# A change to a kernel

A Trainium2 kernel in Tile for eight cores. Each change is traced through the code before it is run; then its result is given, and at the end why.

## The inputs

From the reference program:

~~~python
kernel_name = 'mk_macaron_d1_jaxref_r8_60652c'
_drawn_inputs = setup_float32
def setup_float32(seed: int=0):
    np.random.seed(seed)
    _w = jnp.asarray
    def _L0_attn_setup():
        import jax, jax.numpy as jnp
        import numpy as np
        B, S, D = (4, 256, 128)
        key = jax.random.key(0)
        k1, k2, k3, k4 = jax.random.split(key, 4)
        x = jax.random.normal(k1, (B, S, D), dtype=jnp.float32)
        Qw = jax.random.normal(k2, (D, D), dtype=jnp.float32) / 40
        Kw = jax.random.normal(k3, (D, D), dtype=jnp.float32) / 40
        Vw = jax.random.normal(k4, (D, D), dtype=jnp.float32) / 40
        return {'x': x, 'Qw': Qw, 'Kw': Kw, 'Vw': Vw}
    _L0_attn_in = _L0_attn_setup()
    def _L0_ffn_setup():
        import jax, jax.numpy as jnp
        import numpy as np
        B, S, D, H, E = (2, 256, 128, 512, 8)
        key = jax.random.key(0)
        k0, k1, k2, k3 = jax.random.split(key, 4)
        x = jax.random.normal(k0, (B, S, D), dtype=jnp.float32)
        router_w = jax.random.normal(k1, (E, D), dtype=jnp.float32) * 0.02
        w1 = jax.random.normal(k2, (E, D, H), dtype=jnp.float32) * 0.02
        w2 = jax.random.normal(k3, (E, H, D), dtype=jnp.float32) * 0.02
        return {'x': x, 'router_w': router_w, 'w1': w1, 'w2': w2}
    _L0_ffn_in = _L0_ffn_setup()
    _d = {'L0_attn_x': _L0_attn_in['x'], 'L0_attn_Qw': _L0_attn_in['Qw'], 'L0_attn_Kw': _L0_attn_in['Kw'], 'L0_attn_Vw': _L0_attn_in['Vw'], 'L0_ffn_router_w': _L0_ffn_in['router_w'], 'L0_ffn_w1': _L0_ffn_in['w1'], 'L0_ffn_w2': _L0_ffn_in['w2']}
    _x0 = _d['L0_attn_x']
    _d['L0_attn_x'] = jax.random.normal(jax.random.fold_in(jax.random.key(0), 1), (4, 512, 128), dtype=_x0.dtype)
    del _x0
    return _d
def setup_float32(seed=0):
    import zlib
    import numpy as np
    out = dict(_drawn_inputs(seed))
    spreads = {}
    factors = {'L0_attn_Qw': 8.0, 'L0_attn_Kw': 8.0}
    for name, (base, spread) in spreads.items():
        noise = np.random.default_rng([zlib.crc32(name.encode()), seed]).standard_normal(out[name].shape)
        drawn = base * np.exp(spread * noise) if base else spread * noise
        out[name] = jnp.asarray(drawn.astype(out[name].dtype))
    for name, factor in factors.items():
        out[name] = (out[name] * factor).astype(out[name].dtype)
    return out
def setup_inputs():
    return {k: jnp.asarray(v).astype(jnp.bfloat16) for k, v in setup_float32(0).items()}
~~~

## The kernel

This version passes the check below.

~~~python
import contextlib
import concourse.bass as bass
import concourse.tile as tile
from concourse import mybir
from concourse.libnrt import PhysicalAddress, get_dma_mask_from_physical, logical_to_physical_core_id
BF = mybir.dt.bfloat16
F32 = mybir.dt.float32
U32 = mybir.dt.uint32
ALU = mybir.AluOpType
ACTF = mybir.ActivationFunctionType
AX = mybir.AxisListType
ET = mybir.EngineType
NEG = -1.0e30
E_ = 8
STEP = 0.54
def input_shard_spec():
    return {"L0_attn_x": (("core_a", "core_b"), None, None)}
def route(arm, rank):
    log = arm.logical - arm.logical % 8 + rank
    phys = logical_to_physical_core_id(log, arm.node_id_4)
    dst = PhysicalAddress.from_phys(phys, node_id=arm.node_id_4)
    return dict(pid=dst.pnc, routing_id=dst.rid,
                dma_engine_mask=get_dma_mask_from_physical(int(arm) % 128, phys))
def kernel(tc, ins, outs):
    nc = tc.nc
    out = outs[0]
    x, qw, kw, vw = (ins[k] for k in ("L0_attn_x", "L0_attn_Qw", "L0_attn_Kw", "L0_attn_Vw"))
    rw, w1, w2 = (ins[k] for k in ("L0_ffn_router_w", "L0_ffn_w1", "L0_ffn_w2"))
    with contextlib.ExitStack() as st:
        const = st.enter_context(tc.tile_pool(name="const", bufs=1))
        work = st.enter_context(tc.tile_pool(name="work", bufs=2))
        hpool = st.enter_context(tc.tile_pool(name="hpool", bufs=4))
        ph = st.enter_context(tc.tile_pool(name="ph", bufs=3, space=bass.MemoryType.PSUM))
        py = st.enter_context(tc.tile_pool(name="py", bufs=2, space=bass.MemoryType.PSUM))
        pt = st.enter_context(tc.tile_pool(name="pt", bufs=3, space=bass.MemoryType.PSUM))
        def ct(shape, dt, name):
            return const.tile(shape, dt, name=name)
        xt = ct([128, 2, 2, 128], BF, "xt")
        rwt = ct([8, 128], BF, "rwt")
        qkv = ct([128, 3, 128], BF, "qkv")
        w1t = [ct([128, 512], BF, f"w1_{e}") for e in range(E_)]
        w2t = [ct([128, 4, 128], BF, f"w2_{e}") for e in range(E_)]
        ident = ct([128, 128], BF, "ident")
        mhalf = ct([128, 2], F32, "mhalf")
        iot = ct([128, 8], F32, "iot")
        ones = ct([128, 128], BF, "ones")
        mk = ct([128, 2, 128], BF, "mk")
        mkT = ct([128, 2, 128], BF, "mkT")
        pm = ct([128, 2, 128], BF, "pm")
        V = ct([128, 4, 129], BF, "V")
        rwT = ct([128, 8], BF, "rwT")
        Mt = ct([128, 128], BF, "Mt")
        qkT = ct([128, 2, 128], BF, "qkT")
        x1 = ct([128, 2, 128], F32, "x1")
        x2 = ct([128, 2, 128], F32, "x2")
        xT1 = ct([128, 2, 128], BF, "xT1")
        xT3 = ct([128, 2, 128], BF, "xT3")
        qT = ct([128, 2, 128], BF, "qT")
        own = [ct([128, 128], BF, f"own{t}") for t in range(2)]
        prr = [ct([128, 128], BF, f"prr{t}") for t in range(2)]
        allo = [ct([128, 8, 128], BF, f"allo{t}") for t in range(2)]
        wu = ct([128, 1], F32, "wu")
        for t in range(2):
            nc.vector.memset(allo[t][:], 0.0)
        with tc.collective(replica_groups=[list(range(8))],
                           shared_outs=[prr[0][:], prr[1][:], allo[0][:], allo[1][:]], sems=4) as cc, \
                tc.manual_schedule(engines={ET.PE, ET.Activation, ET.DVE, ET.Pool, ET.SP}):
            nc.sync.dma_start(out=xt[:].rearrange("p t h d -> p t (h d)"),
                              in_=x[:, :, :].rearrange("b (t p h) d -> p (b t) (h d)", t=2, h=2))
            nc.scalar.dma_start(out=w1t[0][:], in_=w1[0, :, :])
            nc.scalar.dma_start(out=rwt[:], in_=rw[:, :])
            nc.sync.dma_start(out=w2t[0][:], in_=w2[0, :, :].rearrange("(p c) d -> p c d", c=4))
            for e in range(1, E_):
                nc.sync.dma_start(out=w1t[e][:], in_=w1[e, :, :])
                nc.sync.dma_start(out=w2t[e][:], in_=w2[e, :, :].rearrange("(p c) d -> p c d", c=4))
                if e == 5:
                    for i, w in enumerate((qw, kw, vw)):
                        nc.sync.dma_start(out=qkv[:, i, :], in_=w[:, :])
            vpid = nc.vector.partition_id()
            hv = nc.vector.snap(vpid % 2)
            nc.gpsimd.memset(ident[:], 0.0)
            nc.gpsimd.memset(mhalf[:], -0.5)
            nc.gpsimd.affine_select(out=ident[:], in_=ident[:], compare_op=ALU.not_equal, fill=1.0, base=0,
                                    pattern=[[-1, 128]], channel_multiplier=1)
            nc.gpsimd.iota(out=iot[:], pattern=[[1, 8]], base=0, channel_multiplier=0,
                           allow_small_or_imprecise_dtypes=True)
            nc.scalar.activation(out=wu[:], in_=mhalf[:, 0:1], func=ACTF.Gelu)
            def late_consts():
                nc.gpsimd.memset(ones[:], 1.0)
                nc.gpsimd.memset(V[:, :, 128:129], 1.0)
                for m, s in ((mk, 1), (mkT, -1)):
                    nc.gpsimd.memset(m[:], 0.0)
                    for i in range(2):
                        nc.gpsimd.affine_select(out=m[:, i, :], in_=m[:, i, :], compare_op=ALU.is_ge, fill=NEG,
                                                base=i - 1, pattern=[[-s, 128]], channel_multiplier=s)
            def rw_transpose():
                rps = pt.tile([128, 8], BF, name="rps", tag="pt")
                nc.tensor.transpose(rps[:], rwt[:], ident[:8, :8])
                nc.vector.tensor_copy(out=rwT[:], in_=rps[:])
            events = []
            def at(t, fn):
                events.append((t, len(events), fn))
            def ln(T, src, dst, after=None):
                c = {}
                def a():
                    c["mv"] = work.tile([128, 2], F32, name="mv")
                    c["rstd"] = work.tile([128, 1], F32, name="rstd")
                    bs = work.tile([128, 6], F32, name="bs")
                    nc.vector.bn_stats(out=bs[:], in_=src)
                    nc.vector.bn_aggr(out=c["mv"][:], in_=bs[:])
                    nc.vector.tensor_scalar(out=c["rstd"][:], in0=c["mv"][:, 1:2], scalar1=1e-5, scalar2=None,
                                            op0=ALU.add)
                def b():
                    nc.gpsimd.tensor_tensor(out=c["rstd"][:], in0=c["rstd"][:], in1=mhalf[:, 0:1], op=ALU.pow)
                def d():
                    c["xn"] = work.tile([128, 128], BF, name="xn")
                    nc.vector.tensor_scalar(out=c["xn"][:], in0=src, scalar1=c["mv"][:, 0:1], scalar2=c["rstd"][:],
                                            op0=ALU.subtract, op1=ALU.mult)
                def e():
                    c["tp"] = pt.tile([128, 128], BF, name="tp", tag="pt")
                    nc.tensor.transpose(c["tp"][:], c["xn"][:], ident[:])
                def f():
                    nc.vector.tensor_copy(out=dst, in_=c["tp"][:])
                at(T, a)
                at(T + 0.45, b)
                at(T + 1.05, d)
                at(T + 1.35, e)
                at(T + 1.5, f)
                return T + 1.75
            def router(T, xT, cw):
                c = {}
                def mm():
                    c["lp"] = pt.tile([128, 8], F32, name="lp", tag="pt")
                    nc.tensor.matmul(c["lp"][:], lhsT=xT, rhs=rwT[:], start=True, stop=True)
                def top():
                    for n, sh, dt in (("mx", 8, F32), ("ix", 8, U32), ("ixf", 2, F32), ("lg", 8, F32), ("th", 8, F32),
                                      ("ps", 8, F32), ("z", 1, F32), ("s", 1, F32), ("ck", 2, F32)):
                        c[n] = work.tile([128, sh], dt, name=n)
                    c["oh"] = work.tile([128, 2, 8], F32, name="oh")
                    nc.vector.tensor_copy(out=c["lg"][:], in_=c["lp"][:])
                    nc.vector.max(out=c["mx"][:], in_=c["lg"][:])
                    nc.vector.tensor_scalar(out=c["th"][:], in0=c["mx"][:], scalar1=c["mx"][:, 0:1], scalar2=None,
                                            op0=ALU.subtract)
                def tanh():
                    nc.scalar.activation(out=c["th"][:], in_=c["th"][:], func=ACTF.Tanh, scale=0.5)
                def idx():
                    nc.vector.max_index(out=c["ix"][:], in_max=c["mx"][:], in_values=c["lg"][:])
                    nc.vector.tensor_copy(out=c["ixf"][:], in_=c["ix"][:, 0:2])
                def fin():
                    th, ps, z, s, ck, oh = (c[n] for n in ("th", "ps", "z", "s", "ck", "oh"))
                    nc.vector.tensor_scalar(out=ps[:], in0=th[:], scalar1=-1.0, scalar2=1.0, op0=ALU.mult, op1=ALU.add)
                    nc.vector.reciprocal(out=ps[:], in_=ps[:])
                    nc.vector.scalar_tensor_tensor(out=ps[:], in0=th[:], scalar=1.0, in1=ps[:], op0=ALU.add,
                                                   op1=ALU.mult)
                    nc.vector.tensor_reduce(out=z[:], in_=ps[:], axis=AX.X, op=ALU.add)
                    nc.vector.tensor_tensor(out=s[:], in0=ps[:, 0:1], in1=ps[:, 1:2], op=ALU.add)
                    nc.vector.scalar_tensor_tensor(out=s[:], in0=z[:], scalar=1e-9, in1=s[:], op0=ALU.mult,
                                                   op1=ALU.add)
                    nc.vector.reciprocal(out=s[:], in_=s[:])
                    nc.vector.tensor_scalar(out=ck[:], in0=ps[:, 0:2], scalar1=s[:], scalar2=0.5, op0=ALU.mult,
                                            op1=ALU.mult)
                    for k in range(2):
                        nc.vector.tensor_scalar(out=oh[:, k, :], in0=iot[:], scalar1=c["ixf"][:, k:k + 1],
                                                scalar2=ck[:, k:k + 1], op0=ALU.is_equal, op1=ALU.mult)
                    nc.vector.tensor_tensor(out=cw[:], in0=oh[:, 0, :], in1=oh[:, 1, :], op=ALU.add)
                at(T, mm)
                at(T + 0.15, top)
                at(T + 0.6, tanh)
                at(T + 0.65, idx)
                at(T + 1.0, fin)
                return T + 2.6
            class Piece:
                def __init__(self, src, xT, cw, res):
                    self.src, self.xT, self.cw, self.res = src, xT, cw, res
                    self.acc, self.y, self.hT = src, None, {}
                def head(self, e):
                    h = ph.tile([128, 4, 128], F32, name="h", tag="ph")
                    for c in range(4):
                        nc.tensor.matmul(h[:, c, :], lhsT=w1t[e][:].rearrange("d (m c) -> d c m", c=4)[:, c, :],
                                         rhs=self.xT, start=True, stop=True)
                    hT = hpool.tile([128, 4, 128], BF, name="hT")
                    nc.scalar.activation(out=hT[:], in_=h[:], func=ACTF.Gelu)
                    self.hT[e] = hT
                def tail(self, e):
                    if e % 2 == 0:
                        self.y = py.tile([128, 2, 128], F32, name="y", tag="py")
                    hT = self.hT.pop(e)
                    y = self.y
                    for c in range(4):
                        nc.tensor.matmul(y[:, e % 2, :], lhsT=hT[:, c, :], rhs=w2t[e][:, c, :],
                                         start=(c == 0), stop=(c == 3))
                    if e % 2:
                        for k in (e - 1, e):
                            if k == E_ - 1:
                                nacc = self.res
                            else:
                                nt = work.tile([128, 128], F32, name="acc", tag="acc", bufs=4)
                                nacc = nt[:]
                            nc.vector.scalar_tensor_tensor(out=nacc, in0=y[:, k % 2, :], scalar=self.cw[:, k:k + 1],
                                                           in1=self.acc, op0=ALU.mult, op1=ALU.add)
                            self.acc = nacc
            def ffn(T, steps, step=STEP, lag=2):
                end = {}
                for i, (p, e) in enumerate(steps):
                    at(T + i * step, lambda p=p, e=e: p.head(e))
                    at(T + (i + lag) * step + 0.01, lambda p=p, e=e: p.tail(e))
                    end[p] = T + (i + lag) * step + 1.0
                return end
            def exchange(t):
                for arm in tc.SwitchCoreId([ET.Pool], n=256):
                    r = route(arm, (arm.logical % 8) ^ 1)
                    cc.remote_dma(prr[t][:], own[t][:], remote_sem=cc.sems[t], **r)
                    cc.wait_inc(cc.sems[t], bin(r["dma_engine_mask"]).count("1"), acquire=[prr[t][:]])
            def gather(t):
                for arm in tc.SwitchCoreId([ET.Pool], n=256):
                    rank = arm.logical % 8
                    if rank:
                        cc.remote_dma(allo[t][:, rank, :], allo[t][:, 0, :], remote_sem=cc.sems[2 + t],
                                      **route(arm, 0))
                    else:
                        n = 0
                        for r in range(1, 8):
                            src = logical_to_physical_core_id(arm.logical + r, arm.node_id_4)
                            n += bin(get_dma_mask_from_physical(src, int(arm) % 128)).count("1")
                        cc.wait_inc(cc.sems[2 + t], n, acquire=[allo[t][:]])
                ov = out[:, :, :].rearrange("b (t p h) d -> t p b (h d)", t=2, h=2)[t]
                nc.sync.dma_start(out=ov, in_=allo[t][:].rearrange("p (b h) d -> p b (h d)", h=2))
            def build_M():
                qps = pt.tile([128, 2, 128], BF, name="qps", tag="pt")
                for i in range(2):
                    nc.tensor.transpose(qps[:, i, :], qkv[:, i, :], ident[:])
                nc.vector.tensor_copy(out=qkT[:], in_=qps[:])
                mps = pt.tile([128, 128], F32, name="mps", tag="pt")
                nc.tensor.matmul(mps[:], lhsT=qkT[:, 0, :], rhs=qkT[:, 1, :], start=True, stop=True)
                nc.vector.tensor_scalar(out=Mt[:], in0=mps[:], scalar1=float(128 ** -0.5), scalar2=None, op0=ALU.mult)
            def peer_masks():
                nc.vector.tensor_copy(out=pm[:, 0, :], in_=mk[:, bass.ds(hv, 1), :])
                nc.vector.tensor_copy(out=pm[:, 1, :], in_=mkT[:, bass.ds(hv, 1), :])
            def attn(T, t, xfer):
                c = {}
                ks = [(own[0], mk[:, 1, :], mkT[:, 1, :]), (prr[0], pm[:, 0, :], pm[:, 1, :])]
                if t:
                    ks = [(own[0], None, None), (prr[0], None, None)] + \
                         [(own[1], mk[:, 1, :], mkT[:, 1, :]), (prr[1], pm[:, 0, :], pm[:, 1, :])]
                n = len(ks)
                q = qT[:, t, :]
                def scores(i):
                    key, m, _ = ks[i]
                    nc.tensor.matmul(c["S"][:, i, :], lhsT=q, rhs=key[:], start=True, stop=m is None)
                    if m is not None:
                        nc.tensor.matmul(c["S"][:, i, :], lhsT=ident[:], rhs=m, start=False, stop=True)
                def scoresT(i):
                    key, _, mT = ks[i]
                    nc.tensor.matmul(c["ST"][:, i, :], lhsT=key[:], rhs=q, start=(i == 0), stop=False)
                    if mT is not None:
                        nc.tensor.matmul(c["ST"][:, i, :], lhsT=ident[:], rhs=mT, start=False, stop=False)
                def value(i):
                    c["v"] = pt.tile([128, 128], F32, name="vp", tag="pt")
                    nc.tensor.matmul(c["v"][:], lhsT=ks[i][0][:], rhs=qkv[:, 2, :], start=True, stop=True)
                    nc.vector.tensor_copy(out=V[:, i, 0:128], in_=c["v"][:])
                def p1():
                    c["q"] = pt.tile([128, 128], F32, name="qp", tag="pt")
                    nc.tensor.matmul(c["q"][:], lhsT=Mt[:], rhs=own[t][:], start=True, stop=True)
                    nc.vector.tensor_copy(out=q, in_=c["q"][:])
                    value(n - 2)
                def p2():
                    c["S"] = pt.tile([128, n, 128], F32, name="S", tag="pt")
                    c["ST"] = pt.tile([128, n, 128], F32, name="ST", tag="pt")
                    for i in range(n - 1):
                        scores(i)
                        scoresT(i)
                def p3():
                    scores(n - 1)
                    scoresT(n - 1)
                    nm = work.tile([128, 1], F32, name="nm")
                    dg = work.tile([128, 128], BF, name="dg")
                    nc.vector.tensor_reduce(out=nm[:], in_=c["S"][:].rearrange("p a b -> p (a b)"), axis=AX.X,
                                            op=ALU.max, negate=True)
                    nc.vector.tensor_scalar(out=dg[:], in0=ident[:], scalar1=nm[:], scalar2=None, op0=ALU.mult)
                    c["dg"] = dg
                    value(n - 1)
                def p4():
                    nc.tensor.matmul(c["ST"][:], lhsT=ones[:],
                                     rhs=c["dg"][:].unsqueeze(1).to_broadcast([128, n, 128]), start=False, stop=True)
                    c["PT"] = work.tile([128, n, 128], BF, name=f"PT{t}")
                    nc.scalar.activation(out=c["PT"][:], in_=c["ST"][:], func=ACTF.Exp)
                def p5():
                    o = pt.tile([128, 129], F32, name="o", tag="pt")
                    for i in range(n):
                        nc.tensor.matmul(o[:], lhsT=c["PT"][:, i, :], rhs=V[:, i, :], start=(i == 0),
                                         stop=(i == n - 1))
                    rl = work.tile([128, 1], F32, name="rl")
                    nc.vector.reciprocal(out=rl[:], in_=o[:, 128:129])
                    nc.vector.scalar_tensor_tensor(out=x2[:, t, :], in0=o[:, 0:128], scalar=rl[:], in1=x1[:, t, :],
                                                   op0=ALU.mult, op1=ALU.add)
                at(T, lambda: exchange(t))
                at(T + 0.05, p1)
                at(T + 0.4, p2)
                at(T + xfer, p3)
                at(T + xfer + 0.95 + 0.3 * t, p4)
                at(T + xfer + 1.5 + 0.5 * t, p5)
                return T + xfer + 2.2 + 0.5 * t
            def chain(T, t, cw):
                T = ln(T, x1[:, t, :], own[t][:])
                T = attn(T, t, 1.4)
                T = ln(T, x2[:, t, :], xT3[:, t, :])
                router(T + 0.02, xT3[:, t, :], cw)
                return T
            cw1 = [ct([128, 8], F32, f"cw1_{t}") for t in range(2)]
            cw3 = [ct([128, 8], F32, f"cw3_{t}") for t in range(2)]
            xsrc = [xt[:, t, bass.ds(hv, 1), :].rearrange("p a d -> p (a d)") for t in range(2)]
            A1 = Piece(xsrc[0], xT1[:, 0, :], cw1[0], x1[:, 0, :])
            B1 = Piece(xsrc[1], xT1[:, 1, :], cw1[1], x1[:, 1, :])
            A2 = Piece(x2[:, 0, :], xT3[:, 0, :], cw3[0], allo[0][:, 0, :])
            B2 = Piece(x2[:, 1, :], xT3[:, 1, :], cw3[1], allo[1][:, 0, :])
            T0 = 2.3
            at(0.0, rw_transpose)
            Ta = ln(T0, xsrc[0], xT1[:, 0, :])
            router(Ta + 0.02, xT1[:, 0, :], cw1[0])
            Tb = ln(T0 + 0.6, xsrc[1], xT1[:, 1, :])
            at(Ta, late_consts)
            router(Ta + 2.4, xT1[:, 1, :], cw1[1])
            at(Ta + 2.9, peer_masks)
            s1 = [(A1, 0), (A1, 1), (B1, 0), (A1, 2), (A1, 3), (B1, 1), (A1, 4), (A1, 5), (B1, 2), (A1, 6), (A1, 7)] + \
                 [(B1, e) for e in range(3, 8)]
            end = ffn(Ta + 0.05, s1)
            at(Ta + 10 * STEP, build_M)
            Ta = chain(end[A1], 0, cw3[0])
            Tb = chain(end[B1], 1, cw3[1])
            end = ffn(Ta, [(A2, e) for e in range(8)] + [(B2, e) for e in range(8)])
            at(end[A2], lambda: gather(0))
            at(end[B2], lambda: gather(1))
            for _, _, fn in sorted(events, key=lambda v: v[:2]):
                fn()
~~~

## The check

Each version is built for the chip and then run in the instruction-level simulator with its race detector on. The run must end, and the outputs must be finite and agree with the reference within bounds. A version can fail by a data race, a semaphore race, a deadlock, NaN or inf, wrong values, a read of memory that it has not written, or a refusal by the build. The simulator fills memory that was never written with NaN and refuses most reads of bytes that still belong to an earlier tile. Tile gives a tile its slot at its first write; tiles of one tag take their slots in the order in which the code first writes them, while other ready work may be reordered; a deadlock over slots is found when the kernel is built.

## Change 1, to the kernel above

~~~diff
--- before.py
+++ after.py
@@ -12,7 +12,8 @@
 ET = mybir.EngineType
 NEG = -1.0e30
 E_ = 8
-STEP = 0.54
+STEP = 0.5
+GROUPS = ((0, 2), (2, 4), (4, 6), (6, 7), (7, 8))
 def input_shard_spec():
     return {"L0_attn_x": (("core_a", "core_b"), None, None)}
 def route(arm, rank):
@@ -31,8 +32,7 @@
         work = st.enter_context(tc.tile_pool(name="work", bufs=2))
         hpool = st.enter_context(tc.tile_pool(name="hpool", bufs=4))
         ph = st.enter_context(tc.tile_pool(name="ph", bufs=3, space=bass.MemoryType.PSUM))
-        py = st.enter_context(tc.tile_pool(name="py", bufs=2, space=bass.MemoryType.PSUM))
-        pt = st.enter_context(tc.tile_pool(name="pt", bufs=3, space=bass.MemoryType.PSUM))
+        pt = st.enter_context(tc.tile_pool(name="pt", bufs=5, space=bass.MemoryType.PSUM))
         def ct(shape, dt, name):
             return const.tile(shape, dt, name=name)
         xt = ct([128, 2, 2, 128], BF, "xt")
@@ -73,9 +73,8 @@
             for e in range(1, E_):
                 nc.sync.dma_start(out=w1t[e][:], in_=w1[e, :, :])
                 nc.sync.dma_start(out=w2t[e][:], in_=w2[e, :, :].rearrange("(p c) d -> p c d", c=4))
-                if e == 5:
-                    for i, w in enumerate((qw, kw, vw)):
-                        nc.sync.dma_start(out=qkv[:, i, :], in_=w[:, :])
+            for i, w in enumerate((qw, kw, vw)):
+                nc.sync.dma_start(out=qkv[:, i, :], in_=w[:, :])
             vpid = nc.vector.partition_id()
             hv = nc.vector.snap(vpid % 2)
             nc.gpsimd.memset(ident[:], 0.0)
@@ -85,6 +84,10 @@
             nc.gpsimd.iota(out=iot[:], pattern=[[1, 8]], base=0, channel_multiplier=0,
                            allow_small_or_imprecise_dtypes=True)
             nc.scalar.activation(out=wu[:], in_=mhalf[:, 0:1], func=ACTF.Gelu)
+            def router_consts():
+                for i in range(2):
+                    nc.gpsimd.memset(rr[i][:, 8:9], -4.0)
+                    nc.gpsimd.memset(uu[i][:, 0:1], 0.5)
             def late_consts():
                 nc.gpsimd.memset(ones[:], 1.0)
                 nc.gpsimd.memset(V[:, :, 128:129], 1.0)
@@ -122,57 +125,71 @@
                 def f():
                     nc.vector.tensor_copy(out=dst, in_=c["tp"][:])
                 at(T, a)
-                at(T + 0.45, b)
-                at(T + 1.05, d)
-                at(T + 1.35, e)
-                at(T + 1.5, f)
-                return T + 1.75
-            def router(T, xT, cw):
-                c = {}
-                def mm():
+                at(T + 0.7, b)
+                at(T + 1.3, d)
+                at(T + 1.7, e)
+                at(T + 1.9, f)
+                return T + 2.2
+            rr = [ct([128, 9], F32, f"rr{i}") for i in range(2)]
+            uu = [ct([128, 2], F32, f"uu{i}") for i in range(2)]
+            def router(T, t, xT, cw):
+                cs = dict(xT=xT, cw=cw, r=rr[t], u=uu[t])
+                def mm(c):
                     c["lp"] = pt.tile([128, 8], F32, name="lp", tag="pt")
-                    nc.tensor.matmul(c["lp"][:], lhsT=xT, rhs=rwT[:], start=True, stop=True)
-                def top():
-                    for n, sh, dt in (("mx", 8, F32), ("ix", 8, U32), ("ixf", 2, F32), ("lg", 8, F32), ("th", 8, F32),
-                                      ("ps", 8, F32), ("z", 1, F32), ("s", 1, F32), ("ck", 2, F32)):
+                    nc.tensor.matmul(c["lp"][:], lhsT=c["xT"], rhs=rwT[:], start=True, stop=True)
+                    for n, sh, dt in (("mx", 8, F32), ("nb", 1, F32), ("ix", 8, U32), ("ixf", 2, F32), ("th", 8, F32),
+                                      ("z", 1, F32), ("s", 1, F32), ("ck", 2, F32)):
                         c[n] = work.tile([128, sh], dt, name=n)
-                    c["oh"] = work.tile([128, 2, 8], F32, name="oh")
-                    nc.vector.tensor_copy(out=c["lg"][:], in_=c["lp"][:])
-                    nc.vector.max(out=c["mx"][:], in_=c["lg"][:])
-                    nc.vector.tensor_scalar(out=c["th"][:], in0=c["mx"][:], scalar1=c["mx"][:, 0:1], scalar2=None,
-                                            op0=ALU.subtract)
-                def tanh():
-                    nc.scalar.activation(out=c["th"][:], in_=c["th"][:], func=ACTF.Tanh, scale=0.5)
-                def idx():
-                    nc.vector.max_index(out=c["ix"][:], in_max=c["mx"][:], in_values=c["lg"][:])
-                    nc.vector.tensor_copy(out=c["ixf"][:], in_=c["ix"][:, 0:2])
-                def fin():
-                    th, ps, z, s, ck, oh = (c[n] for n in ("th", "ps", "z", "s", "ck", "oh"))
-                    nc.vector.tensor_scalar(out=ps[:], in0=th[:], scalar1=-1.0, scalar2=1.0, op0=ALU.mult, op1=ALU.add)
-                    nc.vector.reciprocal(out=ps[:], in_=ps[:])
-                    nc.vector.scalar_tensor_tensor(out=ps[:], in0=th[:], scalar=1.0, in1=ps[:], op0=ALU.add,
-                                                   op1=ALU.mult)
-                    nc.vector.tensor_reduce(out=z[:], in_=ps[:], axis=AX.X, op=ALU.add)
-                    nc.vector.tensor_tensor(out=s[:], in0=ps[:, 0:1], in1=ps[:, 1:2], op=ALU.add)
-                    nc.vector.scalar_tensor_tensor(out=s[:], in0=z[:], scalar=1e-9, in1=s[:], op0=ALU.mult,
-                                                   op1=ALU.add)
-                    nc.vector.reciprocal(out=s[:], in_=s[:])
-                    nc.vector.tensor_scalar(out=ck[:], in0=ps[:, 0:2], scalar1=s[:], scalar2=0.5, op0=ALU.mult,
-                                            op1=ALU.mult)
-                    for k in range(2):
-                        nc.vector.tensor_scalar(out=oh[:, k, :], in0=iot[:], scalar1=c["ixf"][:, k:k + 1],
-                                                scalar2=ck[:, k:k + 1], op0=ALU.is_equal, op1=ALU.mult)
-                    nc.vector.tensor_tensor(out=cw[:], in0=oh[:, 0, :], in1=oh[:, 1, :], op=ALU.add)
-                at(T, mm)
-                at(T + 0.15, top)
-                at(T + 0.6, tanh)
-                at(T + 0.65, idx)
-                at(T + 1.0, fin)
+                    c["eq"] = work.tile([128, 2, 8], F32, name="eq")
+                def tanh(c):
+                    nc.scalar.activation(out=c["th"][:], in_=c["mx"][:], func=ACTF.Tanh, bias=c["nb"][:], scale=0.5)
+                def eq(c, k):
+                    nc.vector.tensor_scalar(out=c["eq"][:, k, :], in0=iot[:], scalar1=c["ixf"][:, k:k + 1],
+                                            scalar2=None, op0=ALU.is_equal)
+                def div(c):
+                    nc.vector.tensor_scalar(out=c["r"][:, 0:8], in0=c["th"][:], scalar1=-1.0, scalar2=1.0,
+                                            op0=ALU.mult, op1=ALU.add)
+                def div2(c):
+                    nc.vector.reciprocal(out=c["r"][:, 0:8], in_=c["r"][:, 0:8])
+                def zsum(c):
+                    nc.vector.tensor_reduce(out=c["z"][:], in_=c["r"][:], axis=AX.X, op=ALU.add)
+                def u(c):
+                    nc.vector.tensor_scalar(out=c["u"][:, 1:2], in0=c["r"][:, 1:2], scalar1=-0.5, scalar2=None,
+                                            op0=ALU.add)
+                def ssum(c):
+                    nc.vector.scalar_tensor_tensor(out=c["s"][:], in0=c["z"][:], scalar=1e-9, in1=c["r"][:, 1:2],
+                                                   op0=ALU.mult, op1=ALU.add)
+                stages = [
+                    (0.0, mm),
+                    (0.2, lambda c: nc.vector.max(out=c["mx"][:], in_=c["lp"][:])),
+                    (0.4, lambda c: nc.vector.tensor_scalar(out=c["nb"][:], in0=c["mx"][:, 0:1], scalar1=-0.5,
+                                                            scalar2=None, op0=ALU.mult)),
+                    (0.45, tanh),
+                    (0.5, lambda c: nc.vector.max_index(out=c["ix"][:], in_max=c["mx"][:], in_values=c["lp"][:])),
+                    (0.7, lambda c: nc.vector.tensor_copy(out=c["ixf"][:], in_=c["ix"][:, 0:2])),
+                    (0.9, lambda c: eq(c, 0)),
+                    (0.95, lambda c: eq(c, 1)),
+                    (1.0, div),
+                    (1.2, div2),
+                    (1.4, zsum),
+                    (1.5, u),
+                    (1.6, ssum),
+                    (1.8, lambda c: nc.vector.reciprocal(out=c["s"][:], in_=c["s"][:])),
+                    (2.0, lambda c: nc.vector.tensor_scalar(out=c["ck"][:], in0=c["u"][:], scalar1=c["s"][:],
+                                                            scalar2=0.5, op0=ALU.mult, op1=ALU.mult)),
+                    (2.2, lambda c: nc.vector.tensor_scalar(out=c["cw"][:], in0=c["eq"][:, 0, :],
+                                                            scalar1=c["ck"][:, 0:1], scalar2=None, op0=ALU.mult)),
+                    (2.4, lambda c: nc.vector.scalar_tensor_tensor(out=c["cw"][:], in0=c["eq"][:, 1, :],
+                                                                   scalar=c["ck"][:, 1:2], in1=c["cw"][:],
+                                                                   op0=ALU.mult, op1=ALU.add)),
+                ]
+                for dt_, fn in stages:
+                    at(T + dt_, lambda fn=fn: fn(cs))
                 return T + 2.6
             class Piece:
                 def __init__(self, src, xT, cw, res):
                     self.src, self.xT, self.cw, self.res = src, xT, cw, res
-                    self.acc, self.y, self.hT = src, None, {}
+                    self.acc, self.y, self.hT, self.done, self.ready = src, None, {}, {}, 0.0
                 def head(self, e):
                     h = ph.tile([128, 4, 128], F32, name="h", tag="ph")
                     for c in range(4):
@@ -182,29 +199,36 @@
                     nc.scalar.activation(out=hT[:], in_=h[:], func=ACTF.Gelu)
                     self.hT[e] = hT
                 def tail(self, e):
-                    if e % 2 == 0:
-                        self.y = py.tile([128, 2, 128], F32, name="y", tag="py")
+                    lo, hi = next(g for g in GROUPS if g[0] <= e < g[1])
+                    if e == lo:
+                        self.y = pt.tile([128, hi - lo, 128], F32, name="y", tag="pt")
                     hT = self.hT.pop(e)
                     y = self.y
                     for c in range(4):
-                        nc.tensor.matmul(y[:, e % 2, :], lhsT=hT[:, c, :], rhs=w2t[e][:, c, :],
+                        nc.tensor.matmul(y[:, e - lo, :], lhsT=hT[:, c, :], rhs=w2t[e][:, c, :],
                                          start=(c == 0), stop=(c == 3))
-                    if e % 2:
-                        for k in (e - 1, e):
-                            if k == E_ - 1:
-                                nacc = self.res
-                            else:
-                                nt = work.tile([128, 128], F32, name="acc", tag="acc", bufs=4)
-                                nacc = nt[:]
-                            nc.vector.scalar_tensor_tensor(out=nacc, in0=y[:, k % 2, :], scalar=self.cw[:, k:k + 1],
-                                                           in1=self.acc, op0=ALU.mult, op1=ALU.add)
-                            self.acc = nacc
+                    if e == hi - 1:
+                        self.done[e] = y
+                def combine(self, e):
+                    lo, hi = next(g for g in GROUPS if g[1] - 1 == e)
+                    y = self.done.pop(e)
+                    for k in range(lo, hi):
+                        if k == E_ - 1:
+                            nacc = self.res
+                        else:
+                            nt = work.tile([128, 128], F32, name="acc", tag="acc", bufs=4)
+                            nacc = nt[:]
+                        nc.vector.scalar_tensor_tensor(out=nacc, in0=y[:, k - lo, :], scalar=self.cw[:, k:k + 1],
+                                                       in1=self.acc, op0=ALU.mult, op1=ALU.add)
+                        self.acc = nacc
             def ffn(T, steps, step=STEP, lag=2):
                 end = {}
                 for i, (p, e) in enumerate(steps):
                     at(T + i * step, lambda p=p, e=e: p.head(e))
                     at(T + (i + lag) * step + 0.01, lambda p=p, e=e: p.tail(e))
-                    end[p] = T + (i + lag) * step + 1.0
+                    if any(g[1] - 1 == e for g in GROUPS):
+                        end[p] = max(T + (i + lag) * step + 0.02, p.ready)
+                        at(end[p], lambda p=p, e=e: p.combine(e))
                 return end
             def exchange(t):
                 for arm in tc.SwitchCoreId([ET.Pool], n=256):
@@ -300,11 +324,11 @@
                 at(T + xfer + 0.95 + 0.3 * t, p4)
                 at(T + xfer + 1.5 + 0.5 * t, p5)
                 return T + xfer + 2.2 + 0.5 * t
-            def chain(T, t, cw):
+            def chain(T, t, p):
                 T = ln(T, x1[:, t, :], own[t][:])
                 T = attn(T, t, 1.4)
                 T = ln(T, x2[:, t, :], xT3[:, t, :])
-                router(T + 0.02, xT3[:, t, :], cw)
+                p.ready = router(T + 0.02, t, xT3[:, t, :], p.cw)
                 return T
             cw1 = [ct([128, 8], F32, f"cw1_{t}") for t in range(2)]
             cw3 = [ct([128, 8], F32, f"cw3_{t}") for t in range(2)]
@@ -313,20 +337,27 @@
             B1 = Piece(xsrc[1], xT1[:, 1, :], cw1[1], x1[:, 1, :])
             A2 = Piece(x2[:, 0, :], xT3[:, 0, :], cw3[0], allo[0][:, 0, :])
             B2 = Piece(x2[:, 1, :], xT3[:, 1, :], cw3[1], allo[1][:, 0, :])
-            T0 = 2.3
-            at(0.0, rw_transpose)
+            def dummies(n):
+                d = ph.tile([128, 4, 128], F32, name="d", tag="ph")
+                for i in range(n):
+                    nc.tensor.matmul(d[:, i % 4, :], lhsT=ident[:], rhs=ident[:], start=True, stop=True)
+            T0 = 2.4
+            for i in range(9):
+                at(0.5 + 0.4 * i, lambda: dummies(4))
             Ta = ln(T0, xsrc[0], xT1[:, 0, :])
-            router(Ta + 0.02, xT1[:, 0, :], cw1[0])
             Tb = ln(T0 + 0.6, xsrc[1], xT1[:, 1, :])
+            at(Ta - 0.3, rw_transpose)
+            at(0.0, router_consts)
             at(Ta, late_consts)
-            router(Ta + 2.4, xT1[:, 1, :], cw1[1])
-            at(Ta + 2.9, peer_masks)
-            s1 = [(A1, 0), (A1, 1), (B1, 0), (A1, 2), (A1, 3), (B1, 1), (A1, 4), (A1, 5), (B1, 2), (A1, 6), (A1, 7)] + \
-                 [(B1, e) for e in range(3, 8)]
+            A1.ready = router(Ta + 0.02, 0, xT1[:, 0, :], cw1[0])
+            B1.ready = router(Tb + 0.02, 1, xT1[:, 1, :], cw1[1])
+            at(Ta + 5, peer_masks)
+            s1 = [(A1, 0), (A1, 1), (A1, 2), (A1, 3), (B1, 0), (A1, 4), (B1, 1), (A1, 5), (A1, 6), (A1, 7)] + \
+                 [(B1, e) for e in range(2, 8)]
             end = ffn(Ta + 0.05, s1)
-            at(Ta + 10 * STEP, build_M)
-            Ta = chain(end[A1], 0, cw3[0])
-            Tb = chain(end[B1], 1, cw3[1])
+            at(Ta + 12.5 * STEP, build_M)
+            Ta = chain(end[A1] + 0.3, 0, A2)
+            Tb = chain(end[B1] + 0.3, 1, B2)
             end = ffn(Ta, [(A2, e) for e in range(8)] + [(B2, e) for e in range(8)])
             at(end[A2], lambda: gather(0))
             at(end[B2], lambda: gather(1))
~~~

### Trace

1. Hunks in order.
 - `STEP` 0.54→0.5; `GROUPS` splits the eight experts 2,2,2,1,1.
 - Pool `py` goes; `pt` gets 5 slots.
 - The `qkv` DMAs move after all the weight DMAs.
 - `router_consts` writes `rr[i][:, 8:9]` and `uu[i][:, 0:1]` on Pool.
 - `ln` is spread over 2.2.
 - The router is rewritten: `lg`, `ps`, `oh` go; `nb`, `eq`, `rr`, `uu` come; `max` and `max_index` read PSUM.
 - `tail` takes `y` from tag `pt`; the accumulation moves into `combine`, placed no earlier than `p.ready`.
 - `chain` takes a Piece. `dummies` write `ph`. Event times and `s1` change.

2. PSUM space. `ph` 3 + `pt` 5 = 8 banks, the whole 16 KiB per partition. The largest `pt` tiles, `S` and `ST` at n=4, are 4·128·4 = 2048 bytes, one bank each. `y` is at most 1024 bytes. It fits exactly.

3. Event times, first half. T0=2.4, so Ta=4.6 and Tb=5.2. The `rw_transpose` event is at 4.3, and the router matmul that reads `rwT` is at 4.62, later in code. `xT1[:,0]` is written at 4.3 and first read at 4.62. `xT1[:,1]` is written at 4.9; its router matmul is at 5.22 and head (B1,0) at 6.65. Every first read follows its write.

4. Is `cw` written before `combine` reads it? Router A ends with the stage at 7.02 and `ready` is 7.22; router B ends at 7.62 and `ready` is 7.82. Tail A1 is at 6.16, so its combine is lifted by `max(T + (i + lag) * step + 0.02, p.ready)` to 7.22. Tail A3 at 7.16 gives a combine also at 7.22, and the event index keeps e=1 before e=3. The chain through `self.acc` is therefore built in order. B1's first combine is at 8.67.

5. Can tag `pt` deadlock with `y` held longer? Live ranges in code order:
 - tpA 4.1–4.3, rps 4.3, lpA 4.62–5.12, tpB 4.7–4.9, lpB 5.22–5.72.
 - yA01 5.66–7.22, yA23 6.66–7.22, yB01 7.66–8.67, yA45 8.16–9.17, yA6 9.66–9.67, yA7 10.16–10.17.
 - yB23 10.66–11.17 with qps and mps inside `build_M` at 10.85, which is three live at most.
 Up to here the peak is about three of five slots. Every releasing read stands earlier in the code than the allocation that would need its slot.

6. Second half. `end[A1]`=10.17, so chain A starts at 10.47: its transpose is at 12.17, p1 at 12.72, p2 at 13.07, p3 at 14.07, p4 at 15.02, p5 at 15.57. S lives 13.07–14.07, ST 13.07–15.02, and yB7 13.16–13.17 lies inside: three live, plus none of yB6 (gone at 12.67). In p3, `value(n - 1)` adds one after S is read. Chain B starts at 13.47: tp 15.17–15.37, p2 16.07, p3 17.07, p4 18.32, p5 19.07. ST of t=1 meets tp of A at 17.97. The second ffn starts at 18.47: yA01 19.48–21.09, yA23 20.48–21.09, yA45 21.48–21.99, lpB 21.99–22.49. The last trips are yB01 23.48–24.59 and yB23 24.48–24.99. Five slots are never exceeded, so no allocation waits on a later instruction.

7. Other tags. `hT`: head i+2 precedes tail i, so three of four slots are live. `acc`, 4 slots, is first written A0 A1 A2 A3 B0 B1 A4 A5 A6 B2…; only the latest value of each piece stays live, at most two plus the one being written. The router tags have 2 slots: routers A and B overlap (4.62–7.02, 5.22–7.62), two instances; the next pair begins at 18.49. `ln` tags: the two first norms overlap, never three.

8. `y` in one bank. Tail e=1 has `start=(c == 0)`, which clears the bank's written-bits while `y[:, 0, :]` is already complete. The Trainium skill's PSUM page states that only bits are cleared and unwritten bytes keep their data. Group 0 receives no more matmuls, and `combine` reads after both tails. Numbers survive.

9. Router arithmetic. With th = tanh((m_k−m_0)/2), softmax terms are p = (1+th)/(1−th) = 2r−1, r = 1/(1−th). `z` sums eight r and the −4.0 column, which is half of Σp. `u` = [0.5, r1−0.5] is half of [p0, p1], since p0=1. Their sum is r1, the `in1` of `ssum`. So ck = 0.5·p/(p0+p1+1e-9·Σp), as before. The bias is `nb` = −0.5·m0 with `scale=0.5`, and ACTIVATE applies scale·in+bias; th0 is 0. The one-hot times ck, summed over two, is the old `cw`. The values agree to fp32 rounding.

10. Who writes the constant columns? `router_consts` at 0.0 writes `rr[:, 8:9]` and `uu[:, 0:1]`; `div` writes only `0:8` and `u` only `1:2`. The closures find `rr` and `uu` because events run at the end. `zsum` at 6.02 reads nine columns, all written. The second routers reuse them with the constants intact.

11. Legality. VectorE may read fp32 PSUM; `max` has one PSUM input. `max_index` takes `in_max` from SBUF and `in_values` from PSUM, so there is one PSUM tensor. `lp` is read only by DVE after the matmul. The Pool additions touch only SBUF. The reduction output is fp32.

12. Dummies. They read `ident`, written by Pool earlier in code, and write all four quarters of `d`; nobody reads `d`. Nine tiles rotate over three `ph` slots, whose only accessor is PE. A question is whether an unread tile holds its slot: the release depends on its accessors, which are the matmuls alone, so it clears.

13. `qkv` load. `peer_masks` at 9.6 follows `late_consts` at 4.6 and precedes the read of `pm` at 14.07.

14. Cross-core. Pool order: b(A) 11.17, exchange(0) 12.67, b(B) 14.17, exchange(1) 15.67, b(A) 16.97, b(B) 20.47, gather(0) 22.99, gather(1) 26.99. Each send depends on earlier Pool work only, and all cores share the order, so the waits are met. At 22.99 the last combine, with the lower index, precedes `gather(0)`; `allo[0][:, 0, :]` is complete. Semaphores and counts are untouched by the diff.

15. Weighing. No fault was found. The riskiest new access is `combine` holding `y` in the shared `pt` tag until `p.ready`; `bufs=5` with at most about three live tiles closes it, and the `max(..., p.ready)` closes the read of `cw`. A remaining doubt is a builder rule about the PSUM operands of `max` and `max_index`, for which no objection appears. The forecast is that it passes.

Verdict before the run: it passes the check (chance of passing: 87 in 100).

### Result

The version passed the check.

## Why change 1 passed

A near version read memory that it had not written, or went out of bounds:

~~~text
concourse.bass_interp.WorkerFailure: Worker process crashed during simulation: 1 (exit code 1), 2 (exit code 1), 3 (exit code 1), 4 (exit code 1), 5 (exit code 1), 6 (exit code 1), 7 (exit code 1), 8 (exit code 1)
Worker 1 raised RuntimeError: Attempt to read data for sbuf tensor xT1_141 (id: 38) accessed memory that's uninitialized
(The other workers' errors are in this exception's `raised`, and on stderr.)
~~~

From that version to this one (the hunks that bear on the fault; 5 others are left out):

~~~diff
--- before.py
+++ after.py
@@ -133,11 +133,6 @@
             rr = [ct([128, 9], F32, f"rr{i}") for i in range(2)]
             uu = [ct([128, 2], F32, f"uu{i}") for i in range(2)]
-            def router(T, pieces):
-                cs = [dict(xT=xT, cw=cw, r=rr[i], u=uu[i]) for i, (xT, cw) in enumerate(pieces)]
-                def each(fn):
-                    def run():
-                        for c in cs:
-                            fn(c)
-                    return run
+            def router(T, t, xT, cw):
+                cs = dict(xT=xT, cw=cw, r=rr[t], u=uu[t])
                 def mm(c):
                     c["lp"] = pt.tile([128, 8], F32, name="lp", tag="pt")
@@ -190,10 +185,10 @@
                 ]
                 for dt_, fn in stages:
-                    at(T + dt_, each(fn))
+                    at(T + dt_, lambda fn=fn: fn(cs))
                 return T + 2.6
             class Piece:
                 def __init__(self, src, xT, cw, res):
                     self.src, self.xT, self.cw, self.res = src, xT, cw, res
-                    self.acc, self.y, self.hT = src, None, {}
+                    self.acc, self.y, self.hT, self.done, self.ready = src, None, {}, {}, 0.0
                 def head(self, e):
                     h = ph.tile([128, 4, 128], F32, name="h", tag="ph")
@@ -349,5 +350,6 @@
             at(0.0, router_consts)
             at(Ta, late_consts)
-            router(Ta + 0.02, [(xT1[:, 0, :], cw1[0]), (xT1[:, 1, :], cw1[1])])
+            A1.ready = router(Ta + 0.02, 0, xT1[:, 0, :], cw1[0])
+            B1.ready = router(Tb + 0.02, 1, xT1[:, 1, :], cw1[1])
             at(Ta + 5, peer_masks)
             s1 = [(A1, 0), (A1, 1), (A1, 2), (A1, 3), (B1, 0), (A1, 4), (B1, 1), (A1, 5), (A1, 6), (A1, 7)] + \
~~~

The easiest place to break is the order of the router matmul for piece B against the write of its operand. Events run in time order and the tracing follows that order, so a read placed earlier in code meets bytes nothing has written.

`Tb = ln(T0 + 0.6, ...)` writes `xT1[:, 1, :]` in its stage `f` at 3.0 + 1.9 = 4.9. This version calls `B1.ready = router(Tb + 0.02, 1, xT1[:, 1, :], cw1[1])`, so `mm` stands at 5.22, after that write. Piece A is safe too: written at 4.3, read at 4.62.

The near version used one router for both pieces, `router(Ta + 0.02, [(xT1[:, 0, :], cw1[0]), (xT1[:, 1, :], cw1[1])])`, and `each` ran `mm` for both at 4.62. With the `T0` and `ln` times of the printed version, piece B's matmul then preceded its write at 4.9 by 0.28. The message names `xT1_141` as read while uninitialized and prints no index; `[:, 1, :]` is the half whose read stands before its write, since piece A's half is written before its own router matmul.

The rule, that never-written memory may as a rule not be read, comes from the stated check and the message. The moved combine is kept behind its weights by `end[p] = max(T + (i + lag) * step + 0.02, p.ready)`: 7.22 for A's first two groups, after `cw` at 7.02. For B, 8.67 already exceeds 7.82.

The trace in hindsight. The forecast was right. Step 3 decided it: "`xT1[:,1]` is written at 4.9; its router matmul is at 5.22", which is the order the near version broke. Step 4's times also recount correctly.

Step 6 is false where it calls yB01 and yB23 "the last trips": yB45 (25.48–25.99), yB6 (26.48–26.49) and yB7 (26.98–26.99) come after them. They do not overlap one another, so the slot count survives.

Step 14 is false where it says "Each send depends on earlier Pool work only". `exchange(0)` sends `own[0]`, which the Vector `tensor_copy` of `ln` writes at 12.37, and `gather(0)` sends `allo[0][:, 0, :]`, which the Vector `scalar_tensor_tensor` of `combine` writes at 22.99. Those writes stand earlier in code, so the conclusion survives.

The pass settles the doubt in step 15 about `max` and `max_index` reading PSUM for the builder and simulator. The chip was not run. No step rested on left-out lines.

To carry over. When staggered pieces are scheduled by event times, compare each reader's event time with that piece's own last producer, especially where one call serves two pieces from the earlier one's time.
